# A change to a kernel

A Trainium2 kernel in raw Bass. Each change is traced through the code before it is run; then its result is given, and at the end why.

## The inputs

The reference program's inputs, by name, type and shape:

~~~text
L0_attn_x: float32 [4, 1024, 128]
L0_attn_W_in: float32 [128, 512]
L0_attn_conv_w: float32 [256, 4]
L0_attn_conv_b: float32 [256]
L0_attn_W_xproj: float32 [256, 40]
L0_attn_W_dt: float32 [8, 256]
L0_attn_b_dt: float32 [256]
L0_attn_A_log: float32 [256, 16]
L0_attn_D: float32 [256]
L0_attn_W_out: float32 [256, 128]
L0_ffn_wg: float32 [128, 8]
L0_ffn_w1: float32 [8, 128, 512]
L0_ffn_b1: float32 [8, 512]
L0_ffn_w2: float32 [8, 512, 128]
L0_ffn_b2: float32 [8, 128]
L1_attn_Wq: float32 [128, 128]
L1_attn_Wk: float32 [128, 128]
L1_attn_Wv: float32 [128, 128]
L1_attn_Wo: float32 [128, 128]
L1_attn_Wf1: float32 [128, 8]
L1_attn_Wf2: float32 [8, 128]
L1_attn_Wg1: float32 [128, 8]
L1_attn_Wg2: float32 [8, 128]
L1_attn_norm_weight: float32 [128]
L1_ffn_phi_w: float32 [2048, 128]
L1_ffn_phi_b: float32 [2048]
L1_ffn_expert_w: float32 [64, 128, 128]
L1_ffn_expert_b: float32 [64, 128]
~~~

## The kernel

This version passes the check below. Parts that the changes do not touch are left out, as marked.

~~~python
from contextlib import ExitStack
import numpy as np
import concourse.bass as bass
from concourse import mybir
F32 = mybir.dt.float32
BF16 = mybir.dt.bfloat16
U32 = mybir.dt.uint32
ALU = mybir.AluOpType
ACT = mybir.ActivationFunctionType
AX = mybir.AxisListType.X
P = 128
CHUNK = 512
EPS = 1e-5
LOWEST = -3.0e38
BATCH, TIME, D = 4, 1024, 128
TOKENS = BATCH * TIME
TILES = TOKENS // P
PER_BATCH = TIME // P
HALVES = TIME // CHUNK
# ... lines 20 to 28 left out
DI, DS, DCONV, RANK = 256, 16, 4, 8
# ... lines 30 to 38 left out
UNITS = 2 * TILES
RING = 4
HW = SOFT // 2
NA = 5
GROUP = 4
PUT = 8
ENGINES = 5
# ... lines 46 to 53 stand in the diff
NB = 4
ROUTES = ((0, 1), (1, 3), (3, 5), (5, 7), (7, 8))
R = len(ROUTES) + 1
CHOOSE, LOCATE = {2: 0, 4: 1, 6: 2}, {3: 0, 5: 1, 7: 2}
NKV = 8
ODD = 2
LEAD = 3
# ... lines 61 to 65 left out
def build(nc, a, out, disp, ytok, bvals, vrows, lrows):
    with ExitStack() as ctx:
# ... lines 68 to 70 left out
        def sem(name):
            if name not in sems:
                sems[name] = ctx.enter_context(nc.semaphore(name))
            return sems[name]
# ... lines 75 to 85 left out
        def resident(name, shape, src, dt=F32):
            t = sb("c_" + name, shape, dt)
            full = t[tuple(slice(None) for _ in shape)]
            loads[name not in ("ident", "rev", "wg", "row_id")].append((full, src))
            return t
        ident = resident("ident", [P, P], a["k_ident"])
# ... lines 92 to 99 left out
        W_x = resident("W_x", [P, DT, RANK + 2 * DS], a["L0_attn_W_xproj"].rearrange("(k p) n -> p k n", p=P))
        W_dt = resident("W_dt", [P, DI], a["h_W_dt"])
        A_log = resident("A_log", [P, DT, DS], a["L0_attn_A_log"].rearrange("(k p) n -> p k n", p=P))
# ... lines 103 to 124 left out
        A_neg = sb("A_neg", [P, DT, DS])
        stats = sb("stats", [P, TILES, 6])
        ln_s = sb("ln_s", [P, 9, TILES])
        stage = sb("stage", [P, HALVES, CHUNK])
# ... lines 129 to 186 left out
        CT = W_in[:, :].rearrange("p (a n) -> p a n", n=DS)
        turned = stage[:, :, :].rearrange("p h (j c) -> p (h j) c", c=P)
# ... lines 189 to 196 left out
        states = cut([NW - 2, TIME])
        w = [phiT[:, TIME * j:TIME * (j + 1)] for j in range(2)] + [states[:, j, :] for j in range(NW - 2)]
        dlt = [delta, delta2]
        BCf = dts[0:2 * DS, :, :].rearrange("p b t -> p (b t)")
# ... lines 201 to 257 left out
        def pbank(i, n=1):
            return ps[:, i, :] if n == 1 else ps[:, i:i + n, :].rearrange("p a b -> p (a b)")
# ... lines 260 to 276 left out
        def weighed(g):
# ... lines 278 to 300 left out
            eng.drain().then_inc(sem("stage"), 1)
            eng.wait_ge(sem("stage"), ENGINES * (k - 1))
        def hold(eng, s, value):
            eng.wait_ge(s, value)
            if not isinstance(value, int):
                eng.nop(nofuse=True)
# ... lines 307 to 319 left out
        def nth(g, states):
            return g // DS * len(states) + states.index(g % DS)
# ... lines 322 to 325 left out
        def _(sp_):
# ... lines 327 to 347 left out
            def experts(m, k):
# ... lines 349 to 362 left out
                def rows(chunk, c, turned):
                    if not below(turned, 1):
                        sp_.wait_ge(sem("d_T"), turned)
                        sp_.wait_ge(sem("y_at"), turned)
                    sp_.dma_start(dtile[:, c, :, :], dsp[:, ds(chunk, 1), :, :].rearrange("p a j d -> p (a j) d"))\
                        .then_inc(sem(f"d_in{c}"), 16)
                def pair(i, first, last=False):
                    for p in range(2):
                        if not (last and p == 1):
# ... lines 372 to 391 left out
            sp_.wait_ge(sem("gated"), CHUNKS)
# ... lines 393 to 399 left out
            for g in range(SCANS):
# ... lines 401 to 404 left out
                if n in POOL_STATES:
                    i = nth(g, POOL_STATES)
# ... lines 407 to 410 left out
                    sp_.dma_start(Cs[:, i % 2, :], bvals[DS + n, TIME * b:TIME * (b + 1)].partition_broadcast(P)).then_inc(sem(f"Cs{i % 2}"), 16)
            sp_.wait_ge(sem("scan_sum"), SCANS)
# ... lines 413 to 417 left out
            def soft(s):
# ... lines 419 to 426 left out
                def load_rows(t):
# ... lines 428 to 430 left out
                    if t >= len(Lt):
                        sp_.wait_ge(sem("turned"), TURNED_STATES + 2 * (TILES * s + t - len(Lt) + 1))
# ... lines 433 to 441 left out
                for u in range(UNITS):
# ... lines 443 to 447 left out
                    if u == UNITS // 2 + PER_BATCH:
# ... lines 449 to 453 left out
            for b in range(BATCH):
                for h in range(HALVES):
# ... lines 456 to 458 left out
                for h in range(HALVES):
                    sp_.wait_ge(sem(f"got{2 * b + h}"), value_rows_stored(2 * b + h))
                rows_by_v = vrows[b].rearrange("(h v) t -> v h t", v=HD)
                for v in range(HD):
                    n = HD * b + v
                    if n >= NB:
                        sp_.wait_ge(sem("scan_in"), SCANS + n + 1 - NB)
# ... lines 466 to 483 left out
        def _(pool):
# ... lines 485 to 491 left out
            def experts(m, k):
# ... lines 493 to 504 left out
                def store(i, first, last=False):
                    for r in range(YR):
                        hold(pool, sem("y_out"), done(m, YR * i + r))
                        for j in range(PER_CHUNK):
                            if last and r >= 2 and j:
# ... lines 510 to 523 left out
            def step_size(v):
                b, h = v // 2, v % 2
                pool.wait_ge(sem("sp3"), v + 1)
                for d in range(DT):
                    part = slice(CHUNK * d, CHUNK * (d + 1))
                    pool.tensor_tensor(dlt[d][:, b * TIME + CHUNK * h:b * TIME + CHUNK * (h + 1)], sp_relu[:, v % SP, part],
                                       sp_ln[:, v % SP, part], ALU.add).then_inc(sem("delta"), 1)
            def input_term(g):
                b, d, n = unit(g)
# ... lines 533 to 542 stand in the diff
                i = nth(g, POOL_STATES)
                hold(pool, sem(f"Cs{i % 2}"), 16 * (i // 2 + 1))
                pool.tensor_tensor(w[g % NW], w[g % NW], Cs[:, i % 2, :], ALU.mult).then_inc(sem("term_pool"), 1)
            for v in range(CHUNKS - 1):
                step_size(v)
            input_term(0)
            input_term(1)
            step_size(CHUNKS - 1)
            pool.wait_ge(sem("delta"), DT * CHUNKS)
            for g in range(0, SCANS, 2):
                if g and (g - 1) % DS in POOL_STATES:
                    output_term(g - 1)
# ... lines 555 to 561 stand in the diff
                base = UNITS * s
                def normalise(u, r):
                    hold(pool, sem("rD"), u + 1)
                    if not below(u, RING):
                        hold(pool, sem("slotX"), u + 1 - RING)
                    pool.tensor_tensor(Dd[:, r, :].rearrange("p (n q) -> p n q", q=PSLOT),
                                       Ed[:, r, :].rearrange("p (n q) -> p n q", q=PSLOT),
                                       over(rD[:, r, :], PSLOT), ALU.mult).then_inc(sem("Dd"), 1)
                def shift(u, r):
# ... lines 571 to 573 left out
                    pool.tensor_tensor(Ed[:, r, PSLOT * NA:].rearrange("p (n q) -> p n q", q=PSLOT),
                                       Lc[:, r, PSLOT * NA:].rearrange("p (n q) -> p n q", q=PSLOT),
                                       over(mD[:, r, NA:], PSLOT), ALU.add).then_inc(sem("Es"), 1)
# ... lines 577 to 594 left out
            def product(n):
                b, v = n // HD, n % HD
                pool.wait_ge(sem(f"row_in{n % NB}"), 16 * (SCANS // NB + 2 + (TILES + n) // NB))
# ... lines 598 to 601 left out
                if n >= NKV:
                    pool.wait_ge(sem("scan_sum"), SCANS + n + 1 - NKV)
                pool.tensor_tensor(kv[n % NKV], k_s[:, b % 2, :], vb[n % NB], ALU.mult).then_inc(sem("scan_in"), 1)
            def query_term(n):
                if n % HD == 0:
                    pool.wait_ge(sem("kq"), 4 * (n // HD + 1))
                pool.wait_ge(sem("scan"), SCANS + n + 1)
                pool.tensor_tensor(kv[n % NKV], kv[n % NKV], q_s[:, n // HD % 2, :], ALU.mult).then_inc(sem("term_pool"), 1)
            def heads(y):
                for h in range(HALVES):
# ... lines 612 to 632 left out
        def _(act):
            chain = Chain(act, "act_chain")
            act.preload_act_table_set("natural_log_exp_and_others")
            def ln_scale(n, c, ring=None):
# ... lines 637 to 640 left out
                act.activation(ln_s[:, 7, at:at + 4], ln_s[:, 6, at:at + 4], ACT.Exp, scale=-0.5)\
                    .then_inc(sem("ln_rstd"), 1)
            def ln_apply(n, c):
                act.wait_ge(sem("ln_shift"), shifted(n, c))
                if c >= 2:
                    act.wait_ge(sem("ln_T"), 8 * n + c - 1)
                for j in range(DVE_SCALES, PER_CHUNK):
                    t = PER_CHUNK * c + j
                    ins = act.activation(normed(n, t), X[:, t, :], ACT.Identity,
                                         bias=ln_s[:, 0, t:t + 1], scale=ln_s[:, 7, t:t + 1])
                ins.then_inc(sem("ln_x_act"), 1)
            def ln_copies(n, b, h, bank):
                c = 2 * b + h
                if n in KEPT:
                    hold(act, sem("ln_x"), 8 * n + c + 1)
                    act.activation(XN[:, ds(4 * c, 4), 0:D], stage[:, h, :].rearrange("p (j d) -> p j d", d=D),
                                   ACT.Copy).then_inc(sem("ln_keep"), 1)
                hold(act, sem("ln_T"), 8 * n + c + 1)
                rows = P - 1 if n == 3 else P
                act.activation(XT[0:rows, ds(b, 1), CONV_PAD + CHUNK * h:CONV_PAD + CHUNK * (h + 1)].rearrange("p a t -> p (a t)"),
                               pbank(bank)[0:rows, :], ACT.Copy).then_inc(sem("ln_XT"), 1)
# ... lines 662 to 667 left out
            def copy_u(v, b, h, first):
                for d in range(DT):
# ... lines 670 to 672 left out
                    act.activation(u_pad[:, d, CONV_PAD + CHUNK * h:CONV_PAD + CHUNK * (h + 1)], pbank(d), ACT.Copy)\
                        .then_inc(sem("u_sb"), 1)
            def first_taps(v, h):
                for d in range(DT):
# ... lines 677 to 679 left out
                    act.activation(cacc[:, d, :], tap(d, h, 0), ACT.Copy, scale=conv_w[:, d, 0:1]).then_inc(sem(f"tap{d}"), 1)
            def experts(m, k):
                hold(act, sem("gates"), 2 * m + 1)
                act.activation(g1[5], g1[4], ACT.Exp).then_inc(sem("g_exp"), 1)
                if m == 1:
                    for c in range(4):
                        act.wait_ge(sem("phi_ps"), c + 1)
                        act.activation(phiT[0:P - 1, CHUNK * c:CHUNK * (c + 1)], pbank(c)[0:P - 1, :], ACT.Copy)\
                            .then_inc(sem("prepared"), 1)
                if m == 0:
                    act.wait_ge(sem("consts1"), 16 * len(loads[1]))
                    chain(act.activation(A_neg[:, :, :], A_log[:, :, :], ACT.Exp))
                    chain(act.activation(A_neg[:, :, :], A_neg[:, :, :], ACT.Copy, scale=-1.0))
                hold(act, sem("gates"), 2 * m + 2)
                for q in range(K):
                    for t in range(TILES):
                        ins = act.activation(diag_g[:, K * t + q, :], ident[:, :], ACT.Copy, scale=gate[:, q, t:t + 1])
                ins.then_inc(sem("diag_g"), 1)
                def evac_T(v, c):
                    hold(act, sem("d_T"), v + 1)
                    act.activation(dT[:, c, :], pbank(c), ACT.Copy).then_inc(sem("dT"), 1)
                base = 16 * m
                evac_T(base, 0)
                def chunks(i, first, last=False):
                    for p in range(2):
                        for c in range(EC):
# ... lines 706 to 711 left out
                            if not (last and p == 1 and c == EC - 1):
# ... lines 713 to 734 left out
            def project(b, first):
                for h in range(HALVES):
# ... lines 737 to 750 left out
            def low_rank(v, b, h):
                hold(act, sem("bc_ps"), v + 1)
                act.activation(BCs[0:96, ds(b * TIME + CHUNK * h, CHUNK)], pbank(6 + h)[0:96, :], ACT.Copy).then_inc(sem("dts"), 1)
                if below(v, 1):
                    act.wait_ge(sem("ones"), 8)
                act.activation(dts[0:LOW, ds(b, 1), CHUNK * h:CHUNK * (h + 1)].rearrange("p a t -> p (a t)"),
                               pbank(6 + h)[0:LOW, :], ACT.Copy).then_inc(sem("dts"), 1)
# ... lines 758 to 765 left out
            def decay(g):
                b, d, n = unit(g)
                if g >= 2:
                    hold(act, sem("scan"), g - 1)
                if g % (DT * DS) == 0:
                    act.wait_ge(sem("delta"), DT * 2 * (b + 1))
                act.activation(pbank(4 - 2 * (g % 2), 2), dlt[d][:, TIME * b:TIME * (b + 1)], ACT.Exp, scale=A_neg[:, d, n:n + 1])\
                    .then_inc(sem("dA"), 1)
            def output_gates():
                act.wait_ge(sem("bc"), 1)
                act.activation(W_in[:, :], pbank(0), ACT.Copy).then_inc(sem("BCs"), 1)
            def skip(q):
                b, d = q // DT, q % DT
                if q:
                    act.wait_ge(sem("yz"), q)
# ... lines 781 to 799 stand in the diff
            softplus(CHUNKS - 1)
            decay(1)
            output_gates()
# ... lines 803 to 817 stand in the diff
                    ln_copies(2, (c - 1) // 2, (c - 1) % 2, 6 if c > 1 else 0)
            ln_copies(2, BATCH - 1, 1, 6)
            stage_end(act, 2)
            experts(1, 2)
            def soft(s, k, beside=None, ahead=None):
                base = UNITS * s
                def copy_xt(t, r):
                    if not below(t, 2):
                        hold(act, sem("L"), base + 2 * t - 2)
                    act.activation(xts[:, r, :], XT[:, ds(t // PER_BATCH, 1), ds(CONV_PAD + (P * t) % TIME, P)]
                                   .rearrange("p a t -> p (a t)"), ACT.Copy).then_inc(sem("xts"), 1)
                def copy_xn(t, r):
                    if not below(t, 2):
                        hold(act, sem("slotX"), base + 2 * t - 2)
                    act.activation(xns[:, r, :], XN[:, ds(t, 1), 0:D].rearrange("p a d -> p (a d)"),
                                   ACT.Copy).then_inc(sem("xns"), 1)
                def copy_L(u, r):
# ... lines 835 to 839 left out
                    act.activation(Lc[:, r, :], pbank(2 * (r % 2), 2), ACT.Copy).then_inc(sem("Lc"), 1)
                def units(i):
                    last = isinstance(i, int) and i == UNITS // RING - 1
                    for r in range(RING):
                        u = RING * i + r
                        if not (last and r == RING - 1):
                            copy_L(u + 1, (r + 1) % RING)
                        if r % 2 == 0:
                            if not last:
# ... lines 849 to 872 left out
                def slots_root(h):
                    act.wait_ge(sem("slot_v"), 2 * s + h + 1)
                    chain(act.activation(slotB[:, 1024 * h:1024 * (h + 1)], pbank(4 + 2 * h, 2), ACT.Ln, bias=eps[:, :]))
                    act.activation(slotB[:, 1024 * h:1024 * (h + 1)], slotB[:, 1024 * h:1024 * (h + 1)], ACT.Exp,
                                   scale=-0.5).then_inc(sem("slot_r"), 1)
# ... lines 878 to 884 left out
                def exp_T(t, p):
                    v = first + t
                    act.wait_ge(sem("turned"), TURNED_STATES + 2 * v + p + 1)
# ... lines 888 to 893 left out
                def inverse_sum(t):
# ... lines 895 to 898 left out
                    if t >= len(Rz):
                        act.wait_ge(sem("weighed"), TURNED_STATES + v + 1 - len(Rz))
                    act.activation(Rz[t % len(Rz)], lnz, ACT.Exp, scale=-1.0).then_inc(sem("Rz"), 1)
                def copy_maxima(c):
# ... lines 903 to 905 left out
                    act.activation(mS, maxima_bank(c), ACT.Copy, scale=-1.0).then_inc(sem("mS"), 1)
                def fill(t, p):
# ... lines 908 to 913 left out
                    act.activation(pbank(2 * p, 2).rearrange("p (a b) -> p a b", b=P),
                                   mS[:, at:at + P].unsqueeze(1).to_broadcast([P, ST // 2, P]), ACT.Copy)\
# ... lines 916 to 957 left out
                act.activation(Wo[:, :], Wo[:, :], ACT.Copy, scale=norm_w[:, 0:1]).then_inc(sem("Wo_w"), 1)
# ... lines 959 to 969 left out
            def value_rows(x):
                if x >= 2:
                    act.preload_act_table(ACT.Sigmoid)
                for h in range(HALVES):
# ... lines 974 to 976 left out
                    act.activation(v_s[:, x % 2, CHUNK * h:CHUNK * (h + 1)], gla_bank(x, "v", h), ACT.Copy).then_inc(sem("v_s"), 1)
            def low_rows(x):
                for h in range(HALVES):
                    act.wait_ge(sem("low_ps"), 2 * x + h + 1)
                    act.activation(low[:, h, :], gla_bank(x, "low", h), ACT.Copy).then_inc(sem("low"), 1)
# ... lines 982 to 984 left out
            def sigmoid_kq(x, j):
                for h in range(HALVES):
# ... lines 987 to 990 left out
            def sigmoid_f(x):
                for h in range(HALVES):
# ... lines 993 to 996 left out
            def sigmoid_g(x):
                for h in range(HALVES):
# ... lines 999 to 1002 left out
            def forget_bank(b):
                act.wait_ge(sem("fg"), 4 * b + 2)
                if b:
                    act.wait_ge(sem("scan"), SCANS + HD * b)
                else:
                    act.wait_ge(sem("kq"), 2)
                act.activation(pbank(0, 2), f_s, ACT.Copy).then_inc(sem("f_bank"), 1)
            def query_bank(b):
                act.wait_ge(sem("kq"), 4 * (b + 1))
                if b:
                    act.wait_ge(sem("term_dve"), DVE_TERMS + len(BY_DVE) * b)
                act.activation(pbank(2, 2), q_s[:, b % 2, :], ACT.Copy).then_inc(sem("q_bank"), 1)
# ... lines 1015 to 1020 left out
            def root(y):
# ... lines 1022 to 1027 left out
                for h in range(HALVES):
                    act.wait_ge(sem("rms0"), 2 * y + h + 1)
                    act.activation(rms[:, h, :], rms[:, h, :], ACT.Exp, scale=-0.5).then_inc(sem("rms"), 1)
# ... lines 1031 to 1044 left out
                act.wait_ge(sem("ln_T"), 8 * 5 + c + 1)
# ... lines 1046 to 1098 left out
            act.wait_ge(sem("scan_in"), SCANS + HD * BATCH)
            soft(1, 5, last_batch, third_batch)
        @block.vector
        def _(dve):
# ... lines 1103 to 1123 left out
                    dve.wait_ge(sem("ln_T"), v - 1)
# ... lines 1125 to 1153 left out
            def locate(m, r, q=0):
# ... lines 1155 to 1161 left out
                chain(dve.tensor_tensor_scan(incl[:, 0:n * E], segments(n), pbank(5)[:, TILES * E:TILES * E + n * E], 0.0,
                                             ALU.mult, ALU.add))
                chain(dve.tensor_tensor(here, incl[:, 0:n * E].rearrange("p (e t) -> p t e", t=n),
                                        pbank(5)[:, 0:n * E].rearrange("p (t e) -> p t e", e=E), ALU.add))
                if r:
                    chain(dve.tensor_tensor(here, here, carry.unsqueeze(1).to_broadcast([P, n, E]), ALU.add))
                    chain(dve.tensor_tensor(carry, carry, by_e[:, :, n - 1], ALU.add))
# ... lines 1169 to 1171 left out
                dve.tensor_scalar(base[:, q, ts], rank[:, q, ts], -float(CAP), float(SLOTS - 1), ALU.mult, ALU.add)
                chain(dve.tensor_reduce(place[:, q, ts], here, AX, ALU.add))
                dve.tensor_scalar(far[:, q, ts], place[:, q, ts], CAP + 0.5, FAR, ALU.is_gt, ALU.mult)
                chain(dve.tensor_tensor(slot[:, q, ts], place[:, q, ts], base[:, q, ts], ALU.add))
                dve.tensor_tensor(put_at[:, TILES * q + PER_CHUNK * c0:TILES * q + PER_CHUNK * c1], slot[:, q, ts], far[:, q, ts],
                                  ALU.add).then_inc(sem("slots"), 1)
# ... lines 1178 to 1185 left out
            for c in range(CHUNKS):
# ... lines 1187 to 1189 left out
                if c == 1:
                    dve.wait_ge(sem("consts0"), 16 * len(loads[0]))
                    chain(dve.tensor_scalar(tri[:, :], tri_f, -1.0, None, ALU.add))
# ... lines 1193 to 1212 left out
            def experts(m, k):
# ... lines 1214 to 1218 left out
                chain(dve.tensor_scalar(den, e2, 1.0, None, ALU.add))
# ... lines 1220 to 1226 left out
                for g in range(TILES // PUT):
                    dve.wait_ge(sem(f"put{g}"), 16 * PUT * (K * m + 1))
                    ids = XN[:, PUT * g:PUT * (g + 1), D]
                    dve.tensor_scalar(ids, ids, 1.0, None, ALU.add).then_inc(sem("second"), 1)
                sbase = 16 * m
                def places(v, r, loaded, used):
# ... lines 1233 to 1238 left out
                    dve.scalar_tensor_tensor(y_at[:, PER_CHUNK * r:PER_CHUNK * (r + 1)], rows, -1.0, empty[:, r, :], ALU.add, ALU.add)\
                        .then_inc(sem("y_at"), 1)
                def add_bias(n, r, e):
                    dve.wait_ge(sem("l2"), done(m, n))
                    dve.tensor_tensor(yo[:, r, :, :], pbank(6 + r % 2).rearrange("p (j d) -> p j d", d=D),
                                      b2[:, ds(e, 1), :].to_broadcast([P, PER_CHUNK, D]), ALU.add).then_inc(sem("y_out"), 1)
                def add_bias_by_tile(n, r):
                    for j in range(PER_CHUNK):
                        dve.wait_ge(sem("l2"), done(m, n, j))
                        dve.tensor_tensor(yo[:, r, j, :], LAST_BANKS[n % 2][j][:, 0:D], b2[:, E - 1, :], ALU.add)\
                            .then_inc(sem("y_out"), 1)
                def chunks(i, first, last=False):
                    for r in range(YR):
                        p, c = r // 2, r % 2
                        v = sbase + 4 * i + r
                        for hb in (1, 3):
                            dve.wait_ge(sem("l1"), HB * v + hb + 1)
                            dve.tensor_scalar(hT[:, c, hb, :], pbank(2 + hb),
                                              b1[:, ds(2 * i + p, 1), hb:hb + 1].rearrange("p a b -> p (a b)"), 0.0,
                                              ALU.add, ALU.max).then_inc(sem("hT_dve"), 1)
                        if last and r == YR - 1:
# ... lines 1260 to 1262 left out
                        if not (last and r == YR - 1):
# ... lines 1264 to 1273 left out
                for grp in range(TILES // GROUP):
                    dve.wait_ge(sem("y_sum"), 8 * m + grp + 1)
                    xb = X[:, GROUP * grp:GROUP * (grp + 1), :]
                    dve.tensor_tensor(xb, xb, weighed(grp).rearrange("p (j d) -> p j d", d=D), ALU.add)\
                        .then_inc(sem("gated"), 1)
                    dve.wait_ge(sem("gated"), 8 * m + grp + 1)
# ... lines 1280 to 1299 left out
            def project(b, first):
                for h in range(HALVES):
                    v = 2 * b + h
                    for j in range(1, DCONV):
                        for d in range(DT):
                            dve.wait_ge(sem(f"tap{d}"), 3 * v + j)
                            dve.scalar_tensor_tensor(cacc[:, d, :], tap(d, h, j), conv_w[:, d, j:j + 1], cacc[:, d, :],
                                                     ALU.mult, ALU.add).then_inc(sem(f"conv{d}" if j == DCONV - 1 else f"tap{d}"), 1)
# ... lines 1308 to 1310 left out
            def magnitude(v):
# ... lines 1312 to 1317 left out
                dve.scalar_tensor_tensor(sp_ln[:, v % SP, :], sp_relu[:, v % SP, :], -2.0, x, ALU.mult, ALU.add).then_inc(sem("sp1"), 1)
# ... lines 1319 to 1328 left out
            def spread_steps_times_u(q):
                b, d = q // DT, q % DT
                dve.wait_ge(sem("scan_in"), DS * (q - 1))
                dve.wait_ge(sem("scan_fill"), 2 * q - 1)
                dve.tensor_tensor(dtu[:, q % 2, :], pbank(0, 2), uc[:, d, b, :], ALU.mult).then_inc(sem("dtu"), 1)
            def scan(g):
                dve.wait_ge(sem("dA"), g + 1)
                dve.wait_ge(sem("scan_in"), g + 1)
                dve.tensor_tensor_scan(w[g % NW], pbank(4 - 2 * (g % 2), 2), w[g % NW], 0.0, ALU.mult, ALU.add)\
                    .then_inc(sem("scan"), 1)
            def output_term(g):
                dve.wait_ge(sem("scan"), g + 1)
                dve.wait_ge(sem("bc"), nth(g, DVE_STATES) + 2)
                dve.tensor_tensor(w[g % NW], w[g % NW], pbank(0, 2), ALU.mult).then_inc(sem("term_dve"), 1)
            def gated(q):
                b, d = q // DT, q % DT
                dve.wait_ge(sem("scan_sum"), DS * (q + 1))
                dve.tensor_tensor(uc[:, d, b, :], pbank(6, 2), zs[:, d, b, :], ALU.mult).then_inc(sem("yz"), 1)
            dve.wait_ge(sem("zs"), DT * CHUNKS)
            steps_times_u(0)
            steps_times_u(1)
# ... lines 1350 to 1363 stand in the diff
                chain(dve.tensor_tensor(xb, xb, projected(c).rearrange("p (j d) -> p j d", d=D), ALU.add))
# ... lines 1365 to 1370 stand in the diff
            number_rows()
            for c in range(2, CHUNKS):
                add_and_measure(c)
                if c in LOCATE:
                    locate(1, LOCATE[c])
                ln_apply(2, c - 1, (c - 1) % 2)
                if c in CHOOSE:
# ... lines 1378 to 1382 left out
            def soft(s, k, beside=None):
# ... lines 1384 to 1393 left out
                def sums(u, r):
                    dve.wait_ge(sem("Ed"), u + 1)
                    dve.tensor_reduce(sD[:, r, NA:], Ed[:, r, PSLOT * NA:].rearrange("p (n q) -> p n q", q=PSLOT), AX, ALU.add)\
# ... lines 1397 to 1423 left out
                def tree(t):
# ... lines 1425 to 1429 left out
                    chain(dve.tensor_tensor(sums8, E[:, 0:8, :], E[:, 8:16, :], ALU.add))
                    chain(dve.tensor_tensor(sums8[:, 0:4, :], sums8[:, 0:4, :], sums8[:, 4:8, :], ALU.add))
                    chain(dve.tensor_tensor(sums8[:, 0:2, :], sums8[:, 0:2, :], sums8[:, 2:4, :], ALU.add))
                    if t >= 2:
                        dve.wait_ge(sem("total"), v - 1)
                    dve.tensor_tensor(part[t % 2], sums8[:, 0, :], sums8[:, 1, :], ALU.add).then_inc(sem("tree"), 1)
                def weigh(t):
                    dve.wait_ge(sem("Rz"), first + t + 1)
                    dve.tensor_tensor(Ec[t % RING], Ec[t % RING], Rz[t % len(Rz)].unsqueeze(1).to_broadcast([P, ST, P]), ALU.mult)\
                        .then_inc(sem("weighed"), 1)
                def residual(t0, t1):
# ... lines 1441 to 1443 left out
                    dve.scalar_tensor_tensor(xb, token_bank(s, t0)[:, P * at:P * (at + t1 - t0)].rearrange("p (j d) -> p j d", d=D), 0.5,
                                             xb, ALU.mult, ALU.add).then_inc(sem("s_add"), 1)
# ... lines 1446 to 1466 left out
                for g in SLOT_BANKS:
# ... lines 1468 to 1472 left out
                    dve.tensor_tensor(Yt[:, 4 * g:4 * (g + 1), :], pbank(4 + g).rearrange("p (s h) -> p s h", h=D),
                                      eb[:, 4 * g:4 * (g + 1), :], ALU.add).then_inc(sem("Yt"), 1)
# ... lines 1475 to 1492 left out
                scan(0)
                scan(1)
                add_and_measure(CHUNKS - 1)
                scan(2)
                ln_apply(4, CHUNKS - 1, 1)
                scan(3)
            def silu_kq(x, j):
                t, c = ((k_s, 1.0), (q_s, float(HD) ** -0.5))[j]
                for h in range(HALVES):
# ... lines 1502 to 1504 left out
            def scan(n):
# ... lines 1506 to 1508 left out
                dve.wait_ge(sem("scan_in"), SCANS + n + 1)
                dve.tensor_tensor_scan(kv[n % NKV], pbank(0, 2), kv[n % NKV], 0.0, ALU.mult, ALU.add)\
                    .then_inc(sem("scan"), 1)
            def query_term(n):
                dve.wait_ge(sem("scan"), SCANS + n + 1)
                dve.wait_ge(sem("q_bank"), n // HD + 1)
                dve.tensor_tensor(kv[n % NKV], kv[n % NKV], pbank(2, 2), ALU.mult).then_inc(sem("term_dve"), 1)
            def gated(y):
                dve.wait_ge(sem("scan_sum"), SCANS + HD * (y + 1))
                dve.tensor_tensor(og[:, y % 2, :], g_s[:, y % 2, :], pbank(4, 2), ALU.mult).then_inc(sem("og"), 1)
            def attended(c):
                dve.wait_ge(sem("a_out"), c + 1)
                xb = X[:, 4 * c:4 * (c + 1), :]
                dve.tensor_tensor(xb, xb, pbank(6 + c % 2).rearrange("p (j d) -> p j d", d=D), ALU.add).then_inc(sem("a_add"), 1)
# ... lines 1523 to 1526 left out
            scan(4)
            scan(5)
            silu_kq(1, 0)
            query_term(2)
            scan(6)
            scan(7)
            silu_kq(1, 1)
            query_term(6)
            for b in range(1, BATCH):
                n = HD * b
                if b == 1:
                    scan(n)
                scan(n + 1)
                if b == BATCH - 1:
                    gated(b - 1)
                scan(n + 2)
                if b == 1:
                    scan(n + 3)
                if b < BATCH - 1:
                    gated(b - 1)
                    silu_kq(b + 1, 0)
                if b > 1:
                    scan(n + 3)
                query_term(n + 2)
                scan(n + 4)
                if b < BATCH - 1:
                    silu_kq(b + 1, 1)
                scan(n + 5)
                scan(n + 6)
                scan(n + 7)
                query_term(n + 6)
                if b < BATCH - 1:
                    scan(n + 8)
# ... lines 1560 to 1570 left out
            def last_batch():
                for h in range(HALVES):
                    attended(6 + h)
                for h in range(HALVES):
# ... lines 1575 to 1577 left out
        def _(pe):
            pe.wait_ge(sem("ones"), 7)
            pe.wait_ge(sem("consts0"), 16 * len(loads[0]))
            def warm(n):
                for _ in range(n):
                    pe.matmul(pbank(7)[:, 0:P], ident[:, :], ident[:, :], start=True, stop=True)
            def ln_turn(n, c, h, bank):
# ... lines 1585 to 1590 left out
                for j in range(PER_CHUNK):
                    row = normed(n, 4 * c + j) if n == 3 else stage[:, h, P * j:P * (j + 1)]
                    ins = pe.transpose(pbank(bank)[:, P * j:P * (j + 1)], row, ident[:, :])
                ins.then_inc(sem("ln_T"), 1)
            def gates(m, c):
# ... lines 1596 to 1599 left out
                for t in range(PER_CHUNK * c, PER_CHUNK * (c + 1)):
                    b, j = t // PER_BATCH, t % PER_BATCH
# ... lines 1602 to 1635 left out
            def experts(m, k):
                base = 16 * m
                def turn(v, c, loaded):
# ... lines 1639 to 1641 left out
                    for j in range(PER_CHUNK):
                        ins = pe.transpose(pbank(c)[:, P * j:P * (j + 1)], dtile[:, c, j, 0:D], ident[:, :])
# ... lines 1644 to 1672 left out
                def chunks(i, first, last=False):
                    for p in range(2):
                        for c in range(EC):
# ... lines 1676 to 1679 left out
                            if not (last and p == 1 and c == 1):
                                turn(v + 1, 1 - c, 8 * m + 2 * i + p + 1 + c)
                            if not (first and p == 0 and c == 0):
                                layer2(v - 1, 1 - c, p if c == 1 else 1 - p, last and p == 1 and c == 1)
# ... lines 1684 to 1688 left out
                def weigh(g):
                    pe.wait_ge(sem(f"got{g}"), 16 * (m + 1))
                    if g >= 4:
                        pe.wait_ge(sem("gated"), 8 * m + g - 3)
                    for j in range(GROUP):
                        t = GROUP * g + j
                        for q in range(K):
                            ins = pe.matmul(weighed(g)[:, P * j:P * (j + 1)], diag_g[:, K * t + q, :], yg[:, t, q, :],
# ... lines 1697 to 1716 left out
            def project(b, first):
                for h in range(HALVES):
                    v = 2 * b + h
                    if first and h == 0:
                        pe.wait_ge(sem("gated"), CHUNKS)
# ... lines 1722 to 1752 left out
            steps(0)
            low_rank(CHUNKS - 1, BATCH - 1, 1)
            pe.wait_ge(sem("zs"), DT * CHUNKS)
            for v in range(1, CHUNKS):
                steps(v)
            pe.wait_ge(sem("sp1"), CHUNKS - 1)
            pe.wait_ge(sem("BCs"), CHUNKS)
# ... lines 1760 to 1791 stand in the diff
                ins.then_inc(sem("bc"), 1)
            def add(g):
                by_pool = g % DS in POOL_STATES
                pe.wait_ge(sem("term_pool" if by_pool else "term_dve"), nth(g, POOL_STATES if by_pool else DVE_STATES) + 1)
                for h in range(HALVES):
                    ins = pe.matmul(pbank(6 + h), ident[:, :], w[g % NW][:, CHUNK * h:CHUNK * (h + 1)],
                                    start=False, stop=(g % DS == DS - 1), skip_group_check=True)
                ins.then_inc(sem("scan_sum"), 1)
            def project_out(c):
                if c == 4:
                    pe.wait_ge(sem("ln_XT"), 8 * 2 + 1)
                if c >= 4:
                    pe.wait_ge(sem("m_add"), c - 3)
                for j in range(PER_CHUNK):
                    t = PER_CHUNK * c + j
                    at = P * (t % PER_BATCH)
                    for d in range(DT):
                        ins = pe.matmul(projected(c)[:, P * j:P * (j + 1)], uc[:, d, t // PER_BATCH, at:at + P], W_out[:, d, :],
# ... lines 1810 to 1829 stand in the diff
            gates(1, 0)
            stream(1, lambda c: ln_turn(2, c, c % 2, 6), project_ahead, 1)
            stage_end(pe, 2)
            pe.wait_ge(sem("consts1"), 16 * (len(loads[1]) + 1))
            for c in range(4):
                pe.matmul(pbank(c), center[:, :], phiT[:, CHUNK * c:CHUNK * (c + 1)], start=True, stop=True).then_inc(sem("phi_ps"), 1)
            pe.wait_ge(sem("prepared"), PHI_FOLDED)
            experts(1, 2)
            def soft(s, k, beside=None):
# ... lines 1839 to 1888 left out
                def turn_maxima(c):
# ... lines 1890 to 1894 left out
                    for j in range(PER_CHUNK):
                        ins = pe.matmul(maxima_bank(c)[:, P * j:P * (j + 1)],
                                        mxW[:, j, :, :].rearrange("p a q -> p (a q)"), ident[:, :],
                                        start=(j == 0), stop=(j == PER_CHUNK - 1), is_transpose=True)
                    ins.then_inc(sem("mS_ps"), 1)
                def turn_logits(t):
                    v = first + t
                    pe.wait_ge(sem(f"row_in{t % len(Lt)}"), loaded_rows(s, t))
                    for p in range(2):
                        pe.wait_ge(sem("fill"), 2 * v + p + 1)
                        for j in range(8):
                            at = 8 * p + j
                            ins = pe.matmul(pbank(2 * p + j // 4)[:, P * (j % 4):P * (j % 4 + 1)],
                                            Lt[t % len(Lt)][:, P * at:P * (at + 1)], ident[:, :],
                                            start=False, stop=(j % 4 == 3), is_transpose=True, skip_group_check=True)
                        ins.then_inc(sem("turned"), 1)
# ... lines 1911 to 1920 left out
                def combine(t):
# ... lines 1922 to 1928 left out
                    pe.wait_ge(sem("weighed"), TURNED_STATES + v + 1)
# ... lines 1930 to 1987 left out
            def values(x, halves=range(HALVES)):
# ... lines 1989 to 1999 left out
            def low_rank(x):
                for h in range(HALVES):
# ... lines 2002 to 2006 left out
            def project_kq(x, j, halves=range(HALVES)):
# ... lines 2008 to 2013 left out
            def project_fg(x, j):
                for h in range(HALVES):
# ... lines 2016 to 2050 left out
                    ins.then_inc(sem("ln_T"), 1)
            def sum_heads(n):
                b, v = n // HD, n % HD
                if v in BY_DVE:
                    pe.wait_ge(sem("term_dve"), DVE_TERMS + len(BY_DVE) * b + BY_DVE.index(v) + 1)
                else:
                    pe.wait_ge(sem("term_pool"), POOL_TERMS + len(BY_POOL) * b + BY_POOL.index(v) + 1)
# ... lines 2058 to 2062 left out
                ins.then_inc(sem("scan_sum"), 1)
# ... lines 2064 to 2172 left out
~~~

## The check

Each version is built for the chip and then run in the instruction-level simulator with its race detector on. The run must end, and the outputs must be finite and agree with the reference within bounds. A version can fail by a data race, a semaphore race, a deadlock, NaN or inf, wrong values, a read of memory that it has not written, or a refusal by the build. The simulator fills memory that was never written with NaN and refuses most reads of bytes that still belong to an earlier tile.

## Change 1, to the kernel above

~~~diff
--- before.py
+++ after.py
@@ -46,8 +46,8 @@
 KEPT = (0, 2)
 GROUPS = BATCH * DT
 SCANS = GROUPS * DS
-POOL_STATES, DVE_STATES = (1, 5, 7, 11, 15), (3, 9, 13)
-TURNED_STATES, POOL_TERMS, DVE_TERMS = SCANS // 2, GROUPS * len(POOL_STATES), GROUPS * len(DVE_STATES)
+TURNED, POOL_STATES, DVE_STATES = (0, 2, 4, 6, 8, 10, 12, 14, 15), (1, 3, 5, 9), (7, 11, 13)
+TURNED_STATES, POOL_TERMS, DVE_TERMS = HALVES * GROUPS * len(TURNED), GROUPS * len(POOL_STATES), GROUPS * len(DVE_STATES)
 NW = 6
 YR = 4
 SP = 4
@@ -533,10 +533,10 @@
                 hold(pool, sem("dtu"), g // DS + 1)
                 hold(pool, sem(f"row_in{g % NB}"), 16 * (g // NB + 2))
                 if g >= NW:
-                    if g % 2:
+                    if (g - NW) % DS in TURNED:
+                        hold(pool, sem("turned"), HALVES * (nth(g - NW, TURNED) + 1))
+                    else:
                         hold(pool, sem("scan_sum"), g + 1 - NW)
-                    else:
-                        hold(pool, sem("turned"), (g - NW) // 2 + 1)
                 pool.tensor_tensor(w[g % NW], dtu[:, g // DS % 2, :], Bs[:, g % NB, :], ALU.mult).then_inc(sem("scan_in"), 1)
             def output_term(g):
                 hold(pool, sem("scan"), g + 1)
@@ -555,7 +555,6 @@
                 if g + 2 < SCANS:
                     input_term(g + 2)
                     input_term(g + 3)
-            output_term(SCANS - 1)
             pool.drain().then_inc(sem("stage"), 1)
             experts(1, 2)
             def soft(s, k, beside=None):
@@ -781,19 +780,18 @@
                 act.activation(pbank(6, 2), uc[:, d, b, :], ACT.Copy, scale=D_skip[:, d:d + 1]).then_inc(sem("scan_fill"), 1)
             def step_sizes(q):
                 b, d = q // DT, q % DT
-                act.wait_ge(sem("weighed"), (DS * (q - 1) + 6) // 2)
+                act.wait_ge(sem("weighed"), HALVES * (nth(DS * (q - 1) + 4, TURNED) + 1))
                 act.activation(pbank(0, 2), dlt[d][:, TIME * b:TIME * (b + 1)], ACT.Copy).then_inc(sem("scan_fill"), 1)
             def weigh_turned(g):
                 b, d, n = unit(g)
-                if g:
-                    act.wait_ge(sem("scan_sum"), g - 1)
-                act.wait_ge(sem("turned"), g // 2 + 1)
                 if g == 0:
                     act.wait_ge(sem("BCs"), CHUNKS + 1)
-                for j in range(PER_BATCH):
-                    ins = act.activation(turned[:, j, :], pbank(j // 4)[:, P * (j % 4):P * (j % 4 + 1)], ACT.Copy,
-                                         scale=CT[:, PER_BATCH * b + j, n:n + 1])
-                ins.then_inc(sem("weighed"), 1)
+                for h in range(HALVES):
+                    act.wait_ge(sem("turned"), HALVES * nth(g, TURNED) + h + 1)
+                    for j in range(4):
+                        ins = act.activation(turned[:, 4 * h + j, :], pbank(h)[:, P * j:P * (j + 1)], ACT.Copy,
+                                             scale=CT[:, PER_BATCH * b + 4 * h + j, n:n + 1])
+                    ins.then_inc(sem("weighed"), 1)
             for v in range(CHUNKS - 1):
                 softplus(v)
             decay(0)
@@ -803,15 +801,21 @@
             act.wait_ge(sem("BCs"), CHUNKS)
             skip(0)
             for g in range(0, SCANS, 2):
-                if g + 2 < SCANS:
+                if g + 2 < SCANS and (g < DS or g % DS != 2):
                     decay(g + 2)
-                weigh_turned(g)
-                if g % DS == 0 and g:
+                if g and g % DS == 0:
+                    weigh_turned(g - 1)
+                    decay(g + 3)
+                    weigh_turned(g)
+                    decay(g + 4)
                     skip(g // DS)
-                if g >= DS and g % DS == 4 and g // DS + 1 < GROUPS:
-                    step_sizes(g // DS + 1)
-                if g + 3 < SCANS:
-                    decay(g + 3)
+                else:
+                    weigh_turned(g)
+                    if g >= DS and g % DS == 4 and g // DS + 1 < GROUPS:
+                        step_sizes(g // DS + 1)
+                    if g + 3 < SCANS:
+                        decay(g + 3)
+            weigh_turned(SCANS - 1)
             for c in range(CHUNKS):
                 ln_scale(2, c)
                 if c:
@@ -1350,14 +1354,13 @@
             for g in range(0, SCANS, 2):
                 q = g // DS
                 scan(g)
+                if q and g % DS == 2:
+                    gated(q - 1)
                 if g and (g - 1) % DS in DVE_STATES:
                     output_term(g - 1)
                 if q and g % DS == 6 and q + 1 < GROUPS:
                     spread_steps_times_u(q + 1)
                 scan(g + 1)
-                if q and g % DS == 0:
-                    gated(q - 1)
-            dve.wait_ge(sem("scan_sum"), SCANS - 1)
             def add_and_measure(c):
                 dve.wait_ge(sem("m_out"), c + 1)
                 xb = X[:, 4 * c:4 * (c + 1), :]
@@ -1365,6 +1368,7 @@
                 dve.nop().then_inc(sem("m_add"), 1)
                 ln_statistics(2, c)
             add_and_measure(0)
+            dve.wait_ge(sem("scan_sum"), SCANS)
             ln_apply(2, 0, 0)
             add_and_measure(1)
             gated(GROUPS - 1)
@@ -1760,32 +1764,29 @@
             for j in range(TILES):
                 ins = pe.matmul(pbank(0)[:, DS * j:DS * (j + 1)], BCs[0:96, P * j:P * (j + 1)], row32[:, DS:2 * DS], start=True, stop=True)
             ins.then_inc(sem("bc"), 1)
-            def bank_free(g):
+            def turn_state(g, h):
+                pe.wait_ge(sem("scan"), g + 1)
                 if g == 0:
                     pe.wait_ge(sem("BCs"), CHUNKS + 1)
                 elif (g - 1) % DS in DVE_STATES:
                     pe.wait_ge(sem("term_dve"), nth(g - 1, DVE_STATES) + 1)
                 if g >= DS and g % DS == 6 and g // DS + 1 < GROUPS:
                     pe.wait_ge(sem("dtu"), g // DS + 2)
-            def turn_state(g):
-                pe.wait_ge(sem("scan"), g + 1)
-                if g:
-                    pe.wait_ge(sem("weighed"), g // 2)
-                bank_free(g)
-                for j in range(PER_BATCH):
-                    ins = pe.transpose(pbank(j // 4)[:, P * (j % 4):P * (j % 4 + 1)], w[g % NW][:, P * j:P * (j + 1)], ident[:, :])
+                for j in range(4):
+                    ins = pe.transpose(pbank(h)[:, P * j:P * (j + 1)], w[g % NW][:, CHUNK * h + P * j:CHUNK * h + P * (j + 1)], ident[:, :])
                 ins.then_inc(sem("turned"), 1)
-            def add_turned(g):
+            def add_turned(g, h):
                 if g % DS == 0:
                     pe.wait_ge(sem("scan_fill"), max(g // DS + 1, 2 * (g // DS)))
-                pe.wait_ge(sem("weighed"), g // 2 + 1)
-                for j in range(PER_BATCH):
-                    ins = pe.matmul(pbank(6 + j // 4)[:, P * (j % 4):P * (j % 4 + 1)], turned[:, j, :], ident[:, :],
+                pe.wait_ge(sem("weighed"), HALVES * nth(g, TURNED) + h + 1)
+                for j in range(4):
+                    ins = pe.matmul(pbank(6 + h)[:, P * j:P * (j + 1)], turned[:, 4 * h + j, :], ident[:, :],
                                     start=False, stop=False, is_transpose=True, skip_group_check=True)
-                ins.then_inc(sem("scan_sum"), 1)
+                if h == HALVES - 1:
+                    ins.then_inc(sem("scan_sum"), 1)
             def spread(g):
                 b, d, n = unit(g)
-                pe.wait_ge(sem("weighed"), g // 2 + 1)
+                pe.wait_ge(sem("weighed"), HALVES * (nth(g - 1, TURNED) + 1))
                 for h in range(HALVES):
                     ins = pe.matmul(pbank(h), row32[:, DS + n:DS + n + 1].to_broadcast([96, P]),
                                     BCs[0:96, TIME * b + CHUNK * h:TIME * b + CHUNK * (h + 1)], start=True, stop=True)
@@ -1810,20 +1811,28 @@
                                         start=(d == 0), stop=(d == DT - 1))
                 ins.then_inc(sem("m_out"), 1)
             for g in range(0, SCANS, 2):
-                turn_state(g)
-                if g:
+                last = g and (g - 1) % DS in TURNED
+                for h in range(HALVES):
+                    if last:
+                        add_turned(g - 1, h)
+                    turn_state(g, h)
+                if g and not last:
                     add(g - 1)
                 if (g + 1) % DS in DVE_STATES:
                     spread(g + 1)
                 if g == SCANS - 2:
                     pe.wait_ge(sem("scan"), SCANS - 1)
                     project_out(0)
-                add_turned(g)
+                for h in range(HALVES):
+                    add_turned(g, h)
+                    if (g + 1) % DS in TURNED:
+                        turn_state(g + 1, h)
             def project_ahead(c):
                 for x in {1: (3,), 2: (4, 5), 3: (6,), 4: (7,)}.get(c, ()):
                     project_out(x)
+            for h in range(HALVES):
+                add_turned(SCANS - 1, h)
             project_out(1)
-            add(SCANS - 1)
             ln_turn(2, 0, 0, 0)
             project_out(2)
             pe.wait_ge(sem("yz"), GROUPS)
~~~

### Trace

1. Hunks in order.
- Constants: even/odd turned states become `TURNED` (9 of 16), with Pool (1,3,5,9) and DVE (7,11,13). `TURNED_STATES` becomes 2·8·9 = 144, counted in halves.
- Pool `input_term`: the slot-reuse wait chooses `turned` or `scan_sum` by membership in `TURNED`. The tail `output_term(SCANS - 1)` is removed.
- ACT: `step_sizes`, `weigh_turned` (per half, banks 0 and 1, `turned` rows 4h..4h+3) and a new loop order for `decay`, `skip` and state 15.
- DVE: `gated(q-1)` moves to g%16==2, after `scan(g)`. The `scan_sum` wait moves after `add_and_measure(0)` and becomes SCANS.
- PE: `turn_state(g,h)`, `add_turned(g,h)`, `spread`, and a loop that interleaves halves. The tail is `add_turned(127,h)` in place of `add(127)`.

2. Partition of states. {0,2,4,6,8,10,12,14,15}, {1,3,5,9} and {7,11,13} cover 0..15 once. GROUPS = 4·DT = 8 (DT = 2), SCANS = 128. `POOL_TERMS` = 32 and `DVE_TERMS` = 24. Increments: `term_pool` gets one per Pool state, 32 in all; `term_dve` gets 24. Pool's loop emits `output_term(g-1)` for odd states only when a later g exists. State 15 is no longer Pool's, so the tail removal loses nothing. Totals close.

3. `turned` and `weighed` totals. PE increments `turned` twice per turned state: 144. ACT increments `weighed` twice per state: 144. Later uses such as `TURNED_STATES + 2 * v + p + 1` and `TURNED_STATES + v + 1` share the base 144; before, both were 64. These close.

4. The sp_ queue uses `POOL_STATES` through `nth` for `Cs`. Its loads run for `n in POOL_STATES`, 32 in total, alternating slots, and Pool's `hold` asks 16·(i//2+1). The sp wait for reuse of Cs stands in unprinted lines 407-410, so it is not judged. Do later `Cs` users carry literal counts? None is printed.

5. PE order, first trips. g=0: `last` = 0, falsy. turn_state(0,0) waits scan≥1 and BCs≥9, writes bank 0, turned=1; turn_state(0,1) writes bank 1, turned=2. (1 in DVE_STATES) is false. add_turned(0,0) waits scan_fill≥max(1,0)=1 and weighed≥1; add_turned(0,1) waits weighed≥2, scan_sum=1. g=2: turn_state(2,h), then add(1) waits term_pool≥1. Is bank h free when turn_state(2,0) writes it? PE executed add_turned(0,0), which waited weighed≥1, ACT's last read of bank 0 for state 0. It is free, and bank 1 follows by weighed≥2.

6. `turned` in SBUF. ACT writes rows 4h.. for the next state after waiting `turned ≥ 2·nth+h+1`. Does that cover PE's read of those rows for the previous state? The old wait was `scan_sum ≥ g-1`. For state 2, turn_state(2,0) is issued after add_turned(0,1), and its increment on completion follows in PE program order: the Trainium skill's TensorE page states matmuls start and complete in program order. So turned=3 implies both adds of state 0 completed.

7. State 14 to 15 within a trip. g=14: add_turned(14,0), turn_state(15,0), add_turned(14,1), turn_state(15,1). turn_state(15,0) overwrites bank 0 after weighed for 14 half 0. ACT writes rows 0..3 for 15 after turned for (15,0), which follows add_turned(14,0). Rows 4..7 wait for (15,1), which follows add_turned(14,1). Then g=16: add_turned(15,0), turn_state(16,0), add_turned(15,1), turn_state(16,1). The same order holds.

8. Counter order at the 14/15/16 boundary. nth(14)=7, nth(15)=8, nth(16)=9. PE increments: (14,0),(14,1),(15,0),(15,1),(16,0),(16,1), monotone with ACT's waits 15,16,17,18,19,20. ACT runs weigh_turned(14) at g=14, weigh_turned(15) at g=16, then weigh_turned(16). Matching.

9. Bank 0/1 against `spread`. Spread occurs for (g+1) in DVE states: g=6, 10, 12. spread(7) waits weighed≥2·(nth(6)+1)=8, so ACT has read both banks. PE writes banks 0-1, `bc` increments. DVE output_term(7) waits `bc ≥ nth+2` = 2 (initial bc=1), reads, term_dve=1. turn_state(8,0): (8-1)%16=7 in DVE, waits term_dve≥1. turn_state(12,·): 11, yes; turn_state(14,·): 13, yes. But after spread(7), add_turned(6,h) does not touch banks 0-1. It closes.

10. `step_sizes(q+1)` on ACT overwrites banks 0-1 in trip g%16==4, after weigh_turned(g). At g=20, q=2: waits weighed ≥ 2·(nth(20)+1). The code's argument is DS·(q-1)+4 = 20, nth = 9+2 = 11, wait 24, ACT's own read. Does PE write these banks between? After turn_state(20), the next bank write is turn_state(22), which has 22%16==6 and waits dtu≥22//16+2 = 3. DVE spread_steps_times_u(2) is at g=22, waits scan_fill≥2·2-1=3, then dtu=3. Is there a spread at (g+1)=21? 5 is not a DVE state. Good. scan_fill order on ACT: skip(0)=1, skip(1) at g=16 =2, step_sizes(2)=3 at g=20, skip(2) at g=32 =4, and add_turned(32) waits max(3,4)=4. Group 1: max(2,2)=2. It closes.

11. Cycle question around dtu: DVE at g=22 runs scan(22), possibly output_term(21) (5, no), spread_steps_times_u(2), which waits scan_in≥16 and scan_fill≥3. step_sizes(2) needs weighed of 20, from PE turned(20), from scan(20). No cycle. `dtu[:, q%2]` for q=2 overwrites group 0's copy, whose readers are input_terms 0..15; scan_in≥16 covers them.

12. `gated` and `skip`. skip(1) at g=16 waits yz≥1. DVE gated(0) at g=18 follows scan(18) and waits scan_sum≥16. Does scan(18) depend on ACT past skip(1)? ACT at g=16: `g + 2 < SCANS and (g < DS or g % DS != 2)` is true, so decay(18) precedes weigh_turned(15), decay(19), weigh_turned(16), decay(20), then skip(1). decay(18) waits scan≥17; scan(16) on DVE needs decay(16).
Decay order: trip 14 issues decay(16), weigh(14), decay(17). Trip 18: `g%DS==2`, so decay(20) is not repeated; then weigh(18), decay(21). Trip 2 has g<DS, so it issues decay(4); at trip 0 decay(2),(3). Each index occurs once in order. At trip 112: 114,115,116; at 126, none.

13. Does decay(20) block ahead of skip(1)? It waits scan≥19, so scan(18), which precedes gated(0) on DVE. gated(0) needs scan_sum≥16: add_turned(15,1), needing weigh_turned(15), issued before decay(19). decay(19) waits scan≥18, so scan(17). scan(17) needs scan_in≥18, and scan(18) needs scan_in≥19.

14. Pool: trip g=16 emits input_term(18),(19); trip 14 emitted 16,17. output_term(15) no longer occurs. input_term(18) waits slot 12: turned≥2·(nth(12)+1)=14. input_term(19): 13 not turned, scan_sum≥14. input_term(20) frees 14: turned≥16. input_term(21) reuses slot of 15: turned≥18. Does `turned` guarantee both halves read? Yes, the second increment is the state's second half. input_term(17) reuses 11: scan_sum≥12. These are reachable without skip(1).

15. scan_sum ordering. PE's counts must equal state order. g=8: turn 8, add(7) → after 6. At g=16: add_turned(15) precedes add_turned(16). At g=14: add(13), add_turned(14). Count after state s is s+1, so scan_sum≥g+1 is exact.

16. Banks 6-7: gated(0) reads after scan_sum≥16; skip(1) writes after yz≥1; add_turned(16,0) waits scan_fill≥2. Between, PE issues turn_state(16), no bank 6 write. At g=16, (17)%16=1, no spread. It closes. DVE scan(19) and Pool need nothing from add_turned(16) before gated.

17. Is a race possible between gated's write to `uc` and skip? skip(1) reads uc for q=1; gated(0) writes q=0. steps use uc for q+1 ≥ 2. Disjoint.

18. dA banks: `pbank(4 - 2 * (g % 2), 2)` is 4-5 or 2-3. Formerly turn_state used banks 0-1 as well (j//4). decay waits scan≥g-1; unchanged.

19. Delta waits: decay(32) needs `delta`≥8 with g%32==0, and Pool finishes step sizes before its loop. Fine.

20. Tail. PE g=126: last → 125%16=13, false; turn_state(126), waits term_dve for 125; add(125). 127 is no DVE state. Then scan≥127 and project_out(0), which increments m_out=1. add_turned(126,h) interleaves turn_state(127,h), waiting scan≥128. Then add_turned(127), project_out(1).
`projected(c)` is in an unprinted line, so its bank for c=0 and 1 is not printed. DVE formerly waited scan_sum≥127 before add_and_measure(0); what did it protect?

21. `add_and_measure(0)` needs m_out≥1, reads projected(0), then ln_statistics. The `ln_apply(2,0,0)` writes `stage`, of which `turned` is a view, so its last reader is add_turned(127,1), scan_sum=128: the moved wait covers it. Which of ACT's writes could overlap PE's read of `turned`?

22. ACT calls no ln_apply for n=2: its tail runs ln_scale and ln_copies, and `ln_copies` reads `stage` and writes XN and XT. ACT's `for c in range(CHUNKS): ln_scale(2, c)` runs after weigh_turned(127). PE's add_turned(127,h) may still be reading. No ACT write in that loop goes to `stage`, so none overlaps that read.

23. project_out(0) on PE reads uc of batch 0, gated by d=0,1, with yz waits. PE waits scan≥127: scan(126) follows gated(q-1) at g=114, so yz≥7 precedes it. uc for batches 0..2 and d=0 of batch 3 are complete; c=0,1,2 need batches 0 and 1. Closed. project_out(1) stands after add_turned(127), whose bank may collide with 0-1 held by turned(127); that state's banks are read once weighed≥144, which add_turned waited. project_out(0) is written while banks 0-1 hold state 126, but its bank choice and position are unchanged. Whether banks 2-5 are free for it: scan≥127 frees 4-5 (g=126 even), and 2-3 are held by decay(127).

24. gated(7) waits scan_sum≥128, then yz=8; PE's tail waits yz≥8 after ln_turn(2,0) and project_out(2). ln_turn(2,0,0,0) writes bank 0, already weighed; it needs ln_x from DVE, which is reachable. No cycle.

25. Weighing. Every changed wait resolves to its own producer. The riskiest access is the reuse of `turned` by ACT without the old `scan_sum` wait, closed by `add_turned` preceding `turn_state` in PE order. The remaining exposure is the unprinted bank of `projected(0)`. The forecast is a pass.

Verdict before the run: it passes the check (chance of passing: 79 in 100).

### Result

The version passed the check.

## Why change 1 passed

A near version failed with a data race:

~~~text
RaceCondition: Single-core race (core 0)
WRITE(stage) without proper synchronization with prior op READ(stage) which is PE instruction #1995, but this WRITE is only synchronized with PE instructions through #1994.
Prior Instruction I-13956 :  PE Matmult wait:S[weighed]>=143 out=[dt.float32@ps_set+3072:[[4096, 128], [1, 128]]] in=[dt.float32@c_ident_set:[[128, 128], [1, 128]], dt.float32@stage_set:[[1024, 128], [1, 128]]] start_tensor_calc=False stop_tensor_calc=False is_transpose=True tile_size=(128, 128) tile_position=(0, 0) 
[cut]
~~~

From that version to this one:

~~~diff
--- before.py
+++ after.py
@@ -1362,5 +1362,4 @@
                     spread_steps_times_u(q + 1)
                 scan(g + 1)
-            dve.wait_ge(sem("scan_sum"), SCANS - 1)
             def add_and_measure(c):
                 dve.wait_ge(sem("m_out"), c + 1)
@@ -1370,4 +1369,5 @@
                 ln_statistics(2, c)
             add_and_measure(0)
+            dve.wait_ge(sem("scan_sum"), SCANS)
             ln_apply(2, 0, 0)
             add_and_measure(1)
~~~

The weak place is the end of the scan. `turned` is a view of `stage`, and state 15 is now in `TURNED`, so the last reader of `stage` moves from state 126 to state 127. In the kernel before the change, `add(SCANS - 1)` read `w`, not `stage`, so a wait of `scan_sum` at `SCANS - 1` = 127 covered every `stage` reader. After the change, 127 only shows that `add_turned(126, 1)` is done.

The near version kept that old wait. The message's read is a PE matmul with `S[weighed]>=143`. For g=127, `nth` is 7·9 + 8 = 71, so half 0 asks 2·71 + 0 + 1 = 143: this is `add_turned(127, 0)`. Its input is `stage_set`, and its output at 3072 is bank 6 (6·512). The writer is cut off; likely it is the `ln_apply(2, 0, 0)` write of layer-norm rows into `stage`.

The passing version drops the old wait and puts `dve.wait_ge(sem("scan_sum"), SCANS)` directly before `ln_apply(2, 0, 0)`. `add_turned` increments `scan_sum` only at `h == HALVES - 1`, so 128 means both halves of state 127 have been read. `add_and_measure(0)` can still run earlier. The rule, from the message, is that a write must be synchronized with the prior read; the count comes from the code.

On a chip. No chip run of this version is shown, and a pass in the simulator leaves that open.

The trace in hindsight. Step 21 decided it: it names `stage` as the view's memory, `add_turned(127,1)` as its last reader, and the moved wait as what covers it. The near version's race confirms that this wait is needed. Step 25 instead ranked ACT's reuse of `turned` as riskiest; step 6 closes that by PE order, and the near version raced at the end of the scan.

The run refuted no step's conclusion here. One detail of step 23 is wrong: no `yz` wait stands before `project_out(0)` in the printed code, and the wait that covers its read of `uc` is `scan` at `SCANS - 1`, as the step goes on to argue. Steps 4, 20 and 23 rested on left-out lines: the `Cs` reuse wait and the bank of `projected(c)`. The pass settles those doubts for the simulator only, and shows no line.

To carry over. When a change moves the last reader of a shared buffer to a later step, recount every wait that guards the buffer's next writer: a count that was one short of the total may have been right only because the final step did not read that buffer.
